# A change to a kernel

A Trainium2 kernel in raw Bass. Each change is traced through the code before it is run; then its result is given, and at the end why.

## The inputs

From the reference program:

~~~python
kernel_name = 'mk_macaron_d1_jaxref_r8_427e64'
~~~

The reference program's inputs, by name, type and shape:

~~~text
L0_attn_x: float32 [8, 1024, 128]
L0_attn_w_norm_in: float32 [128]
L0_attn_w_norm_out: float32 [128]
L0_attn_router_w1: float32 [128, 64]
L0_attn_router_w2: float32 [64, 3]
L0_attn_router_b2: float32 [3]
L0_attn_ttt_w1: float32 [128, 32]
L0_attn_ttt_b1: float32 [32]
L0_attn_ttt_w2: float32 [32, 32]
L0_attn_ttt_b2: float32 [32]
L0_attn_lambdas: float32 [8]
L0_attn_slr_wq1: float32 [128, 32]
L0_attn_slr_wq2: float32 [128, 32]
L0_attn_slr_wk1: float32 [128, 32]
L0_attn_slr_wk2: float32 [128, 32]
L0_attn_slr_wv: float32 [128, 32]
L0_attn_slr_wo: float32 [32, 128]
L0_attn_slr_lam: float32 []
L0_attn_landmarks: float32 [64, 128]
L0_attn_mix_w: float32 [256, 128]
L0_attn_bus_compress: float32 [128, 128]
L0_attn_bus_expand: float32 [128, 128]
L0_attn_bus_publish: float32 [128, 128]
L0_ffn_Wr: float32 [8, 128]
L0_ffn_Wg: float32 [8, 512, 128]
L0_ffn_Wu: float32 [8, 512, 128]
L0_ffn_Wd: float32 [8, 128, 512]
~~~

## The kernel

This version passes the check below. Parts that the changes do not touch are left out, as marked.

~~~python
from contextlib import ExitStack
import concourse.bass as bass
from concourse import mybir
ALU = mybir.AluOpType
ACT = mybir.ActivationFunctionType
AX = mybir.AxisListType
F32 = mybir.dt.float32
F32R = mybir.dt.float32r
U32 = mybir.dt.uint32
P = 128
LN_EPS = 1e-5
FP32_EPS = 1.1920929e-07
def over(ap, axis, shape):
    return ap.unsqueeze(axis).broadcast_to(shape)
def ffn_phase(nc, tag, persist, T, D, E, F, finish):
# ... lines 16 to 26 stand in the diff
    with ExitStack() as ctx:
        def sb(name, shape, dt=F32):
            return ctx.enter_context(nc.sbuf_tensor(tag + name, shape, dt))
        def sem(name):
            return nc.alloc_semaphore(tag + name)
        xn = sb("xn", [P, GT, D])
        xTh, xTl = sb("xTh", [P, 4 * P], F32R), sb("xTl", [P, 4 * P], F32R)
# ... lines 34 to 36 left out
        beats, ties = sb("beats", [P, GT * E, E]), sb("ties", [P, GT * E, E])
# ... lines 38 to 41 left out
        ends = sb("ends", [P, 5, E])
        posf = sb("posf", [P, 2 * GT])
        sidx = sb("sidx", [P, 2 * GT], U32)
        gidx = sb("gidx", [P, 2 * GT], U32)
        pos_all = sb("pos_all", [P, GROUPS * 2 * GT])
        comb_all = sb("comb_all", [P, GROUPS * 2 * GT])
        past = sb("past", [1, NT, E])
# ... lines 49 to 55 stand in the diff
        ysb = sb("ysb", [P, 2, 2, D])
        yg = sb("yg", [P, 2, GT, D])
        xw = sb("xw", [P, 2, D])
        settled = sb("settled", [P, 2])
        bst, mv = sb("bst", [P, GT, 6]), sb("mv", [P, GT, 2])
# ... lines 61 to 72 stand in the diff
        logits_ready, logits_done = sem("logits_ready"), sem("logits_done")
        shifted, exp_done = sem("shifted"), sem("exp_done")
        mask_done, ranks_ready = sem("mask_done"), sem("ranks_ready")
        chain = sem("chain")
        slots_done, experts_done = sem("slots_done"), sem("experts_done")
        scattered = sem("scattered")
        io_go = sem("io_go")
# ... lines 80 to 86 left out
        LINKS = 27
        def cut(start, size):
            return slice(start, start + size) if isinstance(start, int) else bass.ds(start, size)
        def pe_three(out, ah, al, bh, bl, first=True, last=True):
            nc.tensor.matmul(out, ah, bh, start=first, stop=False)
            nc.tensor.matmul(out, al, bh, start=False, stop=False)
            return nc.tensor.matmul(out, ah, bl, start=False, stop=last)
# ... lines 94 to 103 stand in the diff
            n = g * NT + j
            pe.wait_ge(xsl_done, n + 1)
            if not (head and j < 2):
                pe.wait_ge(relu_done, n - 1)
            ah, al, w = xsh[:, j % 2, :], xsl[:, j % 2, :], bass.ds(e * F, F)
            pe_three(psG[:, j % 2, :], ah, al, WgH[:, w], WgL[:, w]).then_inc(gate_ready, 1)
            if not (head and j < 1):
                pe.wait_ge(hid_done, n)
            pe_three(psU[:, 0, :], ah, al, WuH[:, w], WuL[:, w]).then_inc(up_ready, 1)
        def pe_hidT(pe, g, j, head):
            n = g * NT + j
            pe.wait_ge(hid_done, n + 1)
            if not (head and j < 2):
                pe.wait_ge(hl_done, n - 1)
            for f in range(FS):
                i = nc.tensor.transpose(psH[:, j % 2, f * P:f * P + P], h[:, j % 2, f * P:f * P + P], ident[:, :])
            i.then_inc(hidT, 1)
        def pe_down(pe, g, j, e, head):
# ... lines 122 to 132 stand in the diff
            nc.scalar.activation(xsh[:, j % 2, :], psT[:, 0, 0:P], ACT.Copy).then_inc(xsh_done, 1)
        def act_relu(act, g, j, head):
            n = g * NT + j
            act.wait_ge(gate_ready, n + 1)
            if not (head and j < 2):
                act.wait_ge(hid_done, n - 1)
            nc.scalar.activation(rg[:, j % 2, :], psG[:, j % 2, :], ACT.Relu).then_inc(relu_done, 1)
        def act_hh(act, g, j, head):
            n = g * NT + j
            act.wait_ge(hidT, n + 1)
            if not (head and j < 2):
                act.wait_ge(down_ready, n - 1)
            nc.scalar.activation(hh[:, j % 2, :], psH[:, j % 2, :], ACT.Copy).then_inc(hh_done, 1)
        def act_y(act, g, j, head):
            pair = j // 2
            act.wait_ge(down_ready, g * NT + j + 1)
# ... lines 149 to 154 stand in the diff
                                    ALU.subtract).then_inc(xsl_done, 1)
        def dve_hid(dve, g, j, head):
            n = g * NT + j
            dve.wait_ge(relu_done, n + 1)
            dve.wait_ge(up_ready, n + 1)
            if not (head and j < 2):
                dve.wait_ge(hidT, n - 1)
            nc.vector.tensor_tensor(h[:, j % 2, :], rg[:, j % 2, :], psU[:, 0, :], ALU.mult).then_inc(hid_done, 1)
        def dve_hl(dve, g, j):
            dve.wait_ge(hh_done, g * NT + j + 1)
            nc.vector.tensor_tensor(hl[:, j % 2, :], psH[:, j % 2, :], hh[:, j % 2, :].bitcast(F32),
                                    ALU.subtract).then_inc(hl_done, 1)
        def sp_load(sp, g, pair, head):
            q = g * PAIRS + pair
            here = (g & 1) * PAIRS + pair
# ... lines 170 to 187 stand in the diff
        def dve_norm(dve, g, start):
            if not start:
                dve.wait_ge(scattered, g * 16 * IN_FLIGHT)
            for t in range(GT):
                k = cut(g * GT + t, 1)
                i = nc.vector.tensor_scalar(xn[:, t:t + 1, :], X[:, k, :], stats[:, k, 0:1], rstd[:, k],
                                            ALU.subtract, ALU.mult)
            i.then_inc(norm_done, 1)
        def pe_normT(pe, g, c, start):
# ... lines 197 to 203 left out
            for t in range(4):
                i = nc.tensor.transpose(psR[:, 0, t * P:t * P + P], xn[:, 4 * c + t, :], ident[:, :])
            i.then_inc(normT, 1)
        def act_xTh(act, g, c):
            act.wait_ge(normT, QC * g + c + 1)
            nc.scalar.activation(xTh[:, :], psR[:, 0, :], ACT.Copy).then_inc(xTh_done, 1)
        def dve_xTl(dve, g, c):
            dve.wait_ge(xTh_done, QC * g + c + 1)
            nc.vector.tensor_tensor(xTl[:, :], psR[:, 0, :], xTh[:, :].bitcast(F32), ALU.subtract).then_inc(xTl_done, 1)
        def pe_logits(pe, g, c):
            pe.wait_ge(xTl_done, QC * g + c + 1)
            for t in range(4):
                k = slice(t * P, t * P + P)
                i = pe_three(psR[:, 0, t * E:t * E + E], xTh[:, k], xTl[:, k], WrH[:, :], WrL[:, :])
# ... lines 218 to 225 left out
        def along(row):
            return over(red[:, row, :], 2, (P, GT, E))
        def flat(t):
            return t[:, :, :].rearrange("p t e -> p (t e)")
        def dve_route(dve, g, step):
            count = [(0, 1, 4, 9, 16, 19, 24, 25, LINKS)[step]]
            upto = (0, 1, 4, 9, 16, 19, 24, 25, LINKS)[step + 1]
            def link(ins):
                count[0] += 1
                ins.then_inc(chain, 1)
                dve.wait_ge(chain, g * LINKS + count[0])
            if step == 0:
                dve.wait_ge(logits_done, QC * g + QC)
                link(nc.vector.tensor_reduce(red[:, 0, :], lg[:, :, :], AX.X, ALU.max))
                nc.vector.tensor_tensor(lg[:, :, :], lg[:, :, :], along(0), ALU.subtract).then_inc(shifted, 1)
            elif step == 1:
                dve.wait_ge(exp_done, g + 1)
                link(nc.vector.tensor_reduce(red[:, 1, :], ex[:, :, :], AX.X, ALU.add))
                link(nc.vector.reciprocal(red[:, 2, :], red[:, 1, :]))
                link(nc.vector.tensor_tensor(lg[:, :, :], ex[:, :, :], along(2), ALU.mult))
            elif step == 2:
                mine = over(flat(lg), 2, (P, GT * E, E))
                for t in range(GT):
                    other, k = lg[:, t:t + 1, :].broadcast_to((P, E, E)), slice(t * E, t * E + E)
# ... lines 250 to 256 stand in the diff
                count[0] += 1
                dve.wait_ge(mask_done, g + 1)
                dve.sem_inc(chain, 1)
            elif step == 3:
                for r, (pick, place) in enumerate(((pick1, 0.0), (pick2, 1.0))):
                    link(nc.vector.scalar_tensor_tensor(out=flat(pick), in0=flat(rank), scalar=place, in1=flat(lg),
                                                        op0=ALU.is_equal, op1=ALU.mult))
                    link(nc.vector.tensor_reduce(red[:, 3 + r, :], pick[:, :, :], AX.X, ALU.add))
                link(nc.vector.tensor_tensor(red[:, 5, :], red[:, 3, :], red[:, 4, :], ALU.add))
                link(nc.vector.tensor_scalar(red[:, 6, :], red[:, 5, :], FP32_EPS, None, ALU.add))
# ... lines 267 to 270 left out
            elif step == 4:
                dve.wait_ge(ranks_ready, g + 1)
                link(nc.vector.tensor_scalar(ends[:, 0, :], psR[:, 0, 256:256 + E], P / 2 - 0.5, 1.0 / P,
                                             ALU.add, ALU.mult))
                link(nc.vector.tensor_scalar(ends[:, 1, :], ends[:, 0, :], MAGIC, -MAGIC, ALU.add, ALU.add))
                link(nc.vector.tensor_tensor_scan(out=ends[:, 2, :], data0=persist["one8"][:, :], data1=ends[:, 1, :],
                                                  initial=0.0, op0=ALU.mult, op1=ALU.add))
            elif step == 5:
                link(nc.vector.tensor_tensor(ends[:, 3, :], ends[:, 2, :], ends[:, 1, :], ALU.subtract))
                link(nc.vector.tensor_scalar(ends[:, 4, :], ends[:, 3, :], float(P), gbase[:, 0:1], ALU.mult, ALU.add))
                link(nc.vector.tensor_tensor(slot[:, :, :], psR[:, 0, 0:GT * E].rearrange("p (t e) -> p t e", e=E),
                                             over(ends[:, 4, :], 1, (P, GT, E)), ALU.add))
# ... lines 283 to 286 left out
                for r, pick in enumerate((pick1, pick2)):
                    i = nc.vector.tensor_reduce(posf[:, r * GT:r * GT + GT], pick[:, :, :], AX.X, ALU.add)
                link(i)
            elif step == 6:
                nc.vector.tensor_copy(sidx[:, :], posf[:, :]).then_inc(slots_done, 1)
                nc.vector.tensor_scalar(pos_all[:, cut(g * 2 * GT, 2 * GT)], posf[:, :], 1.0, None, ALU.mult)
                link(nc.vector.tensor_scalar(gbase[:, :], gbase[:, :], -1.0, float(NT * P), ALU.mult, ALU.add))
            else:
                link(nc.vector.tensor_tensor(past[:, :, :], jt[:, :, :], over(ends[0:1, 2, :], 1, (1, NT, E)), ALU.is_ge))
                link(nc.vector.tensor_reduce(pastn[:, :], past[:, :, :], AX.X, ALU.add))
# ... lines 297 to 309 left out
        def pool_scatter(pool, g, start):
            pool.wait_ge(slots_done, g + 1)
            if not start:
                pool.wait_ge(scattered, g * 16 * IN_FLIGHT)
                pool.wait_ge(xsT, (g - 1) * NT + 1)
            pool.sem_inc(scatter_go, 1)
            for r in (0, 1):
                for t in range(GT):
                    k = r * GT + t
                    pool.indirect_dma_start(xsort, bass.IndirectOffsetOnAxis(ap=sidx[:, k:k + 1], axis=0),
# ... lines 320 to 323 left out
        def pool_gather(pool, g):
            pool.wait_ge(gidx_done, g + 1)
            for b in (0, 1):
                pool.wait_ge(y_stored[b], 16 * (PAIRS // 2) * (g + 1))
            pool.sem_inc(gather_go, 1)
            for t in range(GT):
                for r in (0, 1):
                    k = r * GT + t
                    pool.indirect_dma_start(yg[:, r, t, :], None, ysort,
                                            bass.IndirectOffsetOnAxis(ap=gidx[:, k:k + 1], axis=0))\
                        .then_inc(gathered[t // 4], 16)
        def dve_combine(dve, g, t):
# ... lines 336 to 340 left out
            nc.vector.scalar_tensor_tensor(out=xw[:, t % 2, :], in0=yg[:, 0, t, :], scalar=comb_all[:, cut(c, 1)],
                                           in1=X[:, k, :].rearrange("p t d -> p (t d)"),
                                           op0=ALU.mult, op1=ALU.add).then_inc(half_added, 1)
# ... lines 344 to 346 left out
            nc.vector.scalar_tensor_tensor(out=X[:, k, :].rearrange("p t d -> p (t d)"), in0=yg[:, 1, t, :],
                                           scalar=comb_all[:, cut(c + GT, 1)], in1=xw[:, t % 2, :],
                                           op0=ALU.mult, op1=ALU.add).then_inc(x_done, 1)
# ... lines 350 to 354 left out
            dve.wait_ge(bst_done, 2 * g + 2)
            nc.vector.tensor_copy(settled[:, :], bst[:, 0, 0:2])
            for t in range(GT):
                i = nc.vector.bn_aggr(mv[:, t, :], bst[:, t, :])
            i.then_inc(mv_done, 1)
            dve.wait_ge(mv_done, g + 1)
            nc.vector.tensor_scalar(stats[:, cut(g * GT, GT), :], mv[:, :, :], 1.0, None, ALU.mult)
# ... lines 362 to 367 stand in the diff
                        pe_xsT(pe, g, j + 1)
                    else:
# ... lines 370 to 385 stand in the diff
                        (pe_normT(pe, g + 1, c // 2, False) if c % 2 == 0 else pe_logits(pe, g + 1, c // 2))
                    if j == AT_RANKS:
                        pe_ranks(pe, g + 1)
        def act_group(act, g, first, last, held):
            for j in range(NT):
                if j < NT - 1:
                    act_xsh(act, g, j + 1)
                elif not last:
# ... lines 394 to 397 left out
                elif not first:
# ... lines 399 to 401 left out
                elif not first:
                    act_y(act, g - 1, NT - 2 + j, False)
                if not last:
# ... lines 405 to 409 left out
        def dve_group(dve, g, first, last, held):
            for j in range(NT):
                if j < NT - 1:
                    dve_xsl(dve, g, j + 1)
                elif not last:
                    dve_xsl(dve, g + 1, 0)
                dve_hid(dve, g, j, first)
                if j >= 1:
# ... lines 418 to 423 stand in the diff
                        dve_norm(dve, g + 1, False)
                    if 0 <= c < 2 * QC:
                        (dve_xTl(dve, g + 1, c // 2) if c % 2 == 0 else dve_logits(dve, g + 1, c // 2))
                    if AT_SOFTMAX <= j < AT_SOFTMAX + 4:
                        dve_route(dve, g + 1, j - AT_SOFTMAX)
                    if AT_RANKS <= j < AT_RANKS + 4:
# ... lines 430 to 435 left out
                    if j == NT - 1 and not finish:
                        dve_stats(dve, g - 1)
        def pool_group(pool, g, first, last, held):
            if not first:
                pool_gather(pool, g - 1)
            if not last:
# ... lines 442 to 451 stand in the diff
                    sp_store(sp, g - 1, PAIRS - 1)
            if finish and not first:
                sp_out(sp, g - 1)
        def sp_out(sp, g):
            sp.wait_ge(x_done, GT * (g + 1))
            sp.dma_start(persist["out"][:, cut(g * GT, GT), :], X[:, cut(g * GT, GT), :]).then_inc(out_done, 16)
        def over_groups(eng, body):
            held = {}
            body(eng, 0, True, False, held)
            with eng.Fori(1, GROUPS - 1) as g:
                body(eng, g, False, False, held)
            body(eng, GROUPS - 1, False, True, held)
        end = GROUPS - 1
# ... lines 465 to 471 stand in the diff
                sp.wait_ge(y_stored[b], 16 * (PAIRS // 2) * GROUPS)
            if finish:
                sp_out(sp, end)
                sp.wait_ge(out_done, 16 * GROUPS)
        @block.tensor
        def _(pe):
# ... lines 478 to 483 left out
            pe_hidT(pe, end, NT - 1, False)
            for j in (NT - 2, NT - 1):
                pe_down(pe, end, j, pe_expert(pe, end, j), False)
        @block.scalar
        def _(act):
# ... lines 489 to 493 left out
            act_hh(act, end, NT - 1, False)
            for j in (NT - 2, NT - 1):
                act_y(act, end, j, False)
        @block.vector
        def _(dve):
            nc.vector.memset(gbase[:, :], 0.0)
            nc.vector.tensor_scalar(mask[:, 0:GT * E], persist["ident"][:, 0:GT * E], 0.0, None, ALU.mult)
            dve_norm(dve, 0, True)
            for c in range(QC):
                dve_xTl(dve, 0, c)
                dve_logits(dve, 0, c)
            for step in range(8):
                dve_route(dve, 0, step)
# ... lines 507 to 512 stand in the diff
            if not finish:
                dve_stats(dve, end)
        @block.gpsimd
        def _(pool):
            pool.wait_ge(persist["cleared"][0], 16 * persist["FILLS"])
            pool.wait_ge(persist["cleared"][1], 3 * 16 * persist["FILLS"])
            pool_scatter(pool, 0, True)
            over_groups(pool, pool_group)
            pool_gather(pool, end)
def moe_constants(nc, tag, persist, ins, T, D, E, F, first):
    X, stats = persist["X"], persist["stats"]
    W = E * F
    TILES = T // P
    with ExitStack() as ctx:
        raw = [ctx.enter_context(nc.sbuf_tensor(tag + f"raw{k}", [P, W], F32)) for k in range(3)]
        wr = ctx.enter_context(nc.sbuf_tensor(tag + "wr", [P, E], F32))
        bst = ctx.enter_context(nc.sbuf_tensor(tag + "bst0", [P, TILES, 6], F32))
        in_w = [ctx.enter_context(nc.semaphore(tag + f"in_w{k}")) for k in range(3)]
        in_x = [ctx.enter_context(nc.semaphore(tag + f"in_x{k}")) for k in range(4)]
        in_wr = ctx.enter_context(nc.semaphore(tag + "in_wr"))
        high = ctx.enter_context(nc.semaphore(tag + "high"))
        bst_ready = ctx.enter_context(nc.semaphore(tag + "bst_ready"))
        made = ctx.enter_context(nc.semaphore(tag + "made"))
        tri = ctx.enter_context(nc.sbuf_tensor(tag + "tri", [P, P], F32))
# ... lines 537 to 543 stand in the diff
        def _(sp):
            sp.dma_start(wr[:, :], ins["WrT"]).then_inc(in_wr, 16)
            for k in range(4 if first else 0):
                sp.dma_start(X[:, k * Q:k * Q + Q, :], persist["x"][:, k * Q:k * Q + Q, :]).then_inc(in_x[k], 16)
            for k in range(3):
                sp.dma_start(raw[k][:, :], ins[pairs[k][2]]).then_inc(in_w[k], 16)
        @block.gpsimd
        def _(pool):
            ident, later, jti = persist["ident"], persist["later"], persist["jti"]
            nc.gpsimd.iota(jti[:, :, :], pattern=[[1, NT], [0, E]], base=0, channel_multiplier=0).then_inc(made, 1)
            nc.gpsimd.memset(ident[:, :], 0.0)
            nc.gpsimd.memset(tri[:, :], 1.0)
            nc.gpsimd.memset(persist["one8"][:, :], 1.0)
            nc.gpsimd.memset(later[:, :, :], 1.0).then_inc(made, 1)
            pool.wait_ge(made, 2)
            nc.gpsimd.affine_select(out=ident[:, :], in_=ident[:, :], compare_op=ALU.not_equal, fill=1.0,
# ... lines 560 to 569 stand in the diff
                part = rows[half * NT * P:(half + 1) * NT * P, :].rearrange("(p r) d -> p (r d)", p=P)
                for k in range(persist["FILLS"]):
                    act.dma_start(part[:, k * ZC:k * ZC + ZC], persist["zero"][:, :]).then_inc(signal, 16)
            if first:
                act.wait_ge(zeroed, 1)
                clear(persist["xsort"], 0, persist["cleared"][0])
            act.wait_ge(in_wr, 16)
# ... lines 577 to 583 stand in the diff
                clear(persist["ysort"], 1, persist["cleared"][1])
            act.wait_ge(made, 3)
            nc.scalar.activation(persist["before"][:, :], tri[:, :], ACT.Copy)
        @block.vector
        def _(dve):
            if first:
                nc.vector.memset(persist["zero"][:, :].bitcast(U32), 0).then_inc(zeroed, 1)
# ... lines 591 to 593 left out
            dve.wait_ge(made, 1)
            nc.vector.tensor_copy(persist["jt"][:, :, :], persist["jti"][:, :, :])
            dve.wait_ge(high, 1)
            nc.vector.tensor_tensor(persist["WrL"][:, :], wr[:, :], persist["WrH"][:, :].bitcast(F32), ALU.subtract)
            for k in range(4 if first else 0):
                dve.wait_ge(in_x[k], 16)
                for t in range(k * Q, k * Q + Q):
                    i = nc.vector.bn_stats(bst[:, t, :], X[:, t, :])
                i.then_inc(bst_ready, 1)
                dve.wait_ge(bst_ready, k + 1)
                for t in range(k * Q, k * Q + Q):
# ... lines 605 to 612 stand in the diff
    with ExitStack() as ctx:
        v = ctx.enter_context(nc.sbuf_tensor(tag + "v", [P, TILES], F32))
        r = ctx.enter_context(nc.sbuf_tensor(tag + "r", [P, TILES], F32))
        q = ctx.enter_context(nc.sbuf_tensor(tag + "q", [P, TILES], F32))
        link = ctx.enter_context(nc.semaphore(tag + "link"))
        block = ctx.enter_context(nc.Block(tag + "norm"))
        LINKS = 6
# ... lines 620 to 625 left out
        def _(dve):
            def root(n, out):
# ... lines 628 to 635 left out
                nc.vector.scalar_tensor_tensor(out=out, in0=v[:, :], scalar=1.5, in1=q[:, :],
                                               op0=ALU.add, op1=ALU.mult).then_inc(link, 1)
                dve.wait_ge(link, n * LINKS + 6)
            nc.vector.tensor_scalar(v[:, :], stats[:, :, 1], LN_EPS, None, ALU.add).then_inc(link, 1)
            root(0, rstd[:, :])
            if inner:
# ... lines 642 to 646 left out
                nc.vector.tensor_scalar(v[:, :], r[:, :], FP32_EPS, None, ALU.add).then_inc(link, 1)
                root(1, persist["rmsin"][:, :])
def attention_constants(nc, persist, ins):
    A = persist["attn"]
    D = ins["mixA"].shape[0]
    with ExitStack() as ctx:
        raw = ctx.enter_context(nc.sbuf_tensor("aw_raw", [P, 4 * P], F32))
# ... lines 654 to 659 left out
        high = ctx.enter_context(nc.semaphore("aw_high"))
# ... lines 661 to 665 left out
        def _(sp):
            sp.dma_start(raw[:, :], ins["wproj"]).then_inc(raw_in, 16)
            sp.dma_start(woT[:, :], ins["woT"]).then_inc(loaded, 16)
            sp.dma_start(A["mixA"][:, :], ins["mixA"]).then_inc(loaded, 16)
            sp.dma_start(A["lam"][:, :], ins["lambdas"]).then_inc(lam_in, 16)
            for n in ("mixB", "wv", "w1", "w2", "b2", "w_in", "w_out", "slam", "lm", "lmT", "compress", "publish", "expand"):
                sp.dma_start(A[n][:, :], ins[n]).then_inc(loaded, 16)
            sp.wait_ge(loaded, 16 * 15)
        @block.scalar
        def _(act):
            act.wait_ge(raw_in, 16)
            nc.scalar.activation(A["wpH"][:, :], raw[:, :], ACT.Copy).then_inc(high, 1)
# ... lines 678 to 684 left out
        def _(dve):
# ... lines 686 to 698 left out
            dve.wait_ge(high, 1)
            nc.vector.tensor_tensor(A["wpL"][:, :], raw[:, :], A["wpH"][:, :].bitcast(F32), ALU.subtract)
            dve.wait_ge(lam_in, 16)
            nc.vector.tensor_scalar(A["oml"][:, :], A["lam"][:, :], -1.0, 1.0, ALU.mult, ALU.add)
# ... lines 703 to 711 left out
def attention_phase(nc, persist, T, BATCH):
    A = persist["attn"]
    X, stats, rstd, ident = persist["X"], persist["stats"], persist["rstd"], persist["ident"]
    rmsin = persist["rmsin"]
    D, DH = 128, A["DH"]
# ... lines 717 to 723 left out
    with ExitStack() as ctx:
        def sb(name, shape, dt=F32):
            return ctx.enter_context(nc.sbuf_tensor("at_" + name, shape, dt))
        def sem(name):
            return ctx.enter_context(nc.semaphore("at_" + name))
# ... lines 729 to 794 left out
        def half(h):
            return slice(h * H, h * H + H)
        def tile_cols(t):
            return slice(t * P, t * P + P)
        def xtiles(b):
            return slice(b * TT, b * TT + TT) if isinstance(b, int) else bass.ds(b * TT, TT)
        def xtile(b, t):
            return slice(b * TT + t, b * TT + t + 1) if isinstance(b, int) else bass.ds(b * TT + t, 1)
        def pe_xT(pe, b, q, h, start):
# ... lines 804 to 806 left out
            for t in range(4):
                i = nc.tensor.transpose(psS[:, h, tile_cols(t)], xn[:, 4 * h + t, :], ident[:, :])
# ... lines 809 to 848 left out
        def act_base(act, b, q, h):
            act.wait_ge(base_ready, 2 * b + h + 1)
            nc.scalar.activation(base[:, q, 4 * h:4 * h + 4, :].rearrange("p t d -> p (t d)"), psM[:, :],
                                 ACT.Copy).then_inc(base_done, 1)
# ... lines 853 to 866 left out
        def pe_row(pe, b, g):
# ... lines 868 to 873 left out
            for t in range(4):
                i = nc.tensor.transpose(psM[0:R + 1, tile_cols(t)], A["mpad"][:, TT * m + 4 * h + t, :], ident[:, :])
            i.then_inc(row_ready, 1)
        def act_xT(act, b, q, h, start):
# ... lines 878 to 881 left out
            nc.scalar.activation(xnT[:, half(h)], psS[:, h, :], ACT.Copy, accum_out=rsum[:, h:h + 1]).then_inc(xT_done, 1)
            if h == 0 and not start:
                act.wait_ge(proj_ready, 8 * b)
            nc.scalar.activation(xnTh[:, half(h)], psS[:, h, :], ACT.Copy).then_inc(xTh_done, 1)
        def act_proj(act, b, k, start):
# ... lines 887 to 889 left out
            nc.scalar.activation(projh[0:R, k % 2, :], psS[0:R, k % 2, :], ACT.Copy).then_inc(projh_done, 1)
# ... lines 891 to 899 left out
        def act_row(act, b, q, g):
            m, h = group(g)
            act.wait_ge(row_ready, 4 * b + g + 1)
            nc.scalar.activation(A["Q"][R:R + 1, q, m, half(h)], psM[R:R + 1, :], ACT.Copy).then_inc(row_done, 1)
        def dve_y(dve, b, q, start):
            if not start:
                dve.wait_ge(r1_ready, b)
            for t in range(TT):
                k = xtile(b, t)
                i = nc.vector.tensor_scalar(Y[:, t:t + 1, :], X[:, k, :], stats[:, k, 0:1], rstd[:, k],
                                            ALU.subtract, ALU.mult)
            i.then_inc(y_done, 1)
            dve.wait_ge(y_done, b + 1)
            nc.vector.tensor_tensor(X[:, xtiles(b), :], X[:, xtiles(b), :], Y[:, :, :], ALU.add).then_inc(xr_done, 1)
# ... lines 914 to 918 left out
        def pool_xTl(pool, b, q, h):
            pool.wait_ge(xTh_done, 2 * b + h + 1)
            nc.gpsimd.tensor_tensor(xnTl[:, half(h)], xnT[:, half(h)], xnTh[:, half(h)].bitcast(F32),
                                    ALU.subtract).then_inc(xTl_done, 1)
        def dve_proj(dve, b, q, k):
# ... lines 924 to 926 left out
            nc.vector.scalar_tensor_tensor(out=A[side][0:R, q, m, half(h)], in0=projh[0:R, k % 2, :].bitcast(F32),
                                           scalar=A["sgn" + side][0:R, :], in1=psS[0:R, h, :],
                                           op0=ALU.mult, op1=ALU.add).then_inc(proj_done, 1)
# ... lines 930 to 933 left out
        def dve_ema(dve, b, start):
# ... lines 935 to 939 left out
            nc.vector.tensor_tensor_scan(out=ssmT[:, :], data0=A["lam"][:, 0:1].broadcast_to((P, SEQ)),
                                         data1=ema_in[:, :], initial=0.0, op0=ALU.mult, op1=ALU.add).then_inc(ema_done, 1)
        def dve_r1(dve, b, q):
            n = [RCH * b]
            def link(ins):
                n[0] = n[0] + 1
                ins.then_inc(rchain, 1)
                dve.wait_ge(rchain, n[0])
# ... lines 948 to 955 left out
            link(nc.vector.tensor_scalar(col[0:64, 1:2], col[0:64, 0:1], 1.0, None, ALU.add))
# ... lines 957 to 963 left out
        def dve_r2(dve, b, q):
            n = [RCH * b + 5]
            def link(ins):
                n[0] = n[0] + 1
                ins.then_inc(rchain, 1)
                dve.wait_ge(rchain, n[0])
            dve.wait_ge(r2_ready, b + 1)
            nc.vector.tensor_copy(acol[:, :], psS[0:NL, 1, 8:9])
            link(nc.vector.tensor_tensor(p3[:, 0:3], psS[:, 1, 0:3], A["b2"][:, :], ALU.add))
            link(nc.vector.tensor_reduce(p3[:, 4:5], p3[:, 0:3], AX.X, ALU.max))
            nc.vector.tensor_scalar(p3[:, 0:3], p3[:, 0:3], p3[:, 4:5], None, ALU.subtract).then_inc(r2_shift, 1)
# ... lines 975 to 977 left out
            link(nc.vector.tensor_tensor(pl[:, q, 0:1], p3[:, 1:2], p3[:, 2:3], ALU.add))
            nc.vector.scalar_tensor_tensor(out=pl[:, q, 1:2], in0=pl[:, q, 0:1], scalar=-1.0, in1=A["slam"][:, :],
                                           op0=ALU.mult, op1=ALU.mult).then_inc(r2_done, 1)
        def dve_r3(dve, b, q):
            dve.wait_ge(r3_ready, b + 1)
            dve.wait_ge(ema_done, b + 1)
            nc.vector.scalar_tensor_tensor(out=ssmT[:, SEQ - 1:SEQ], in0=psS[:, 1, 16:17], scalar=p3[:, 2:3],
                                           in1=ssmT[:, SEQ - 1:SEQ], op0=ALU.mult, op1=ALU.add).then_inc(r3_done, 1)
# ... lines 986 to 1029 left out
        def dve_mix(dve, b, q, t):
# ... lines 1031 to 1039 left out
            nc.vector.scalar_tensor_tensor(out=O[:, t, :], in0=psM[:, 0:D], scalar=coef[:, t, 0:1],
                                           in1=base[:, q, t, :], op0=ALU.mult, op1=ALU.add).then_inc(mchain, 1)
            dve.wait_ge(mchain, n + 3)
            nc.vector.scalar_tensor_tensor(out=O[:, t, :], in0=psM[:, D + 1:2 * D + 1], scalar=coef[:, t, 1:2],
                                           in1=O[:, t, :], op0=ALU.mult, op1=ALU.add).then_inc(o_done, 1)
        def dve_ms(dve, b):
            dve.wait_ge(sq_done, TT * b + TT)
            nc.vector.tensor_scalar(ms[:, :], ss[:, :], 1.0 / D, FP32_EPS, ALU.mult, ALU.add).then_inc(ms_done, 1)
# ... lines 1048 to 1056 left out
        def pe_bus(pe, b, k):
# ... lines 1058 to 1061 left out
            else:
# ... lines 1063 to 1065 left out
                elif k == 2:
# ... lines 1067 to 1070 left out
        def dve_bus(dve, b, k):
            dve.wait_ge(bus_ready, 4 * b + k + 1)
            if k == 0:
                i = nc.vector.tensor_scalar(busc[:, 0:1], psM[:, 0:1], ybus[:, :], 1.0 / SEQ, ALU.add, ALU.mult)
            elif k == 1:
# ... lines 1076 to 1079 left out
        def dve_x(dve, b):
# ... lines 1081 to 1083 left out
            nc.vector.tensor_tensor(O[:, :, :], X[:, k, :], O[:, :, :], ALU.add).then_inc(xa_done, 1)
            dve.wait_ge(xa_done, 2 * b + 1)
            dve.wait_ge(bus_ready, 4 * b + 4)
            nc.vector.tensor_tensor(O[:, :, :], O[:, :, :], psM[:, 0:D].unsqueeze(1).broadcast_to((P, TT, D)),
                                    ALU.add).then_inc(xa_done, 1)
# ... lines 1089 to 1099 left out
        def pe_turn(pe, b, q, first, last):
            for u in range(UNITS):
# ... lines 1102 to 1109 left out
                if not last:
# ... lines 1111 to 1127 left out
            if not last:
                for g in range(4):
                    pe_row(pe, b + 1, g)
        def act_turn(act, b, q, first, last):
            for u in range(UNITS):
# ... lines 1133 to 1135 left out
                if not last:
# ... lines 1137 to 1147 left out
            if not last:
                for g in range(4):
                    act_row(act, b + 1, 1 - q, g)
        def dve_turn(dve, b, q, first, last):
            for u in range(UNITS):
# ... lines 1153 to 1156 left out
                if not last:
# ... lines 1158 to 1179 left out
                if not last and u >= 8:
# ... lines 1181 to 1183 left out
        def pool_turn(pool, b, q, first, last):
            if not last:
# ... lines 1186 to 1197 left out
        end, eq = BATCH - 1, (BATCH - 1) % 2
        block = ctx.enter_context(nc.Block("at_block"))
        @block.tensor
        def _(pe):
# ... lines 1202 to 1215 left out
            for t in range(TT):
                pe_mix(pe, end, eq, t)
            for k in range(4):
                pe_bus(pe, end, k)
        @block.scalar
        def _(act):
# ... lines 1222 to 1232 left out
            for t in range(TT):
                act_sq(act, end, t)
        @block.vector
        def _(dve):
# ... lines 1237 to 1248 left out
            for t in range(TT):
                dve_mix(dve, end, eq, t)
            dve_ms(dve, end)
            dve_o2(dve, end)
            for k in range(3):
                dve_bus(dve, end, k)
            dve_x(dve, end)
        @block.gpsimd
        def _(pool):
# ... lines 1258 to 1260 left out
            pool_rr(pool, end)
def program(nc, ins, out):
    T, D = ins["x"].shape
    E = ins["WrT"].shape[1]
    F = ins["WgT"].shape[1] // E
    BATCH = ins["batches"]
# ... lines 1267 to 1269 left out
    with ExitStack() as ctx:
        def sb(name, shape, dt=F32, where=None):
            return (where or ctx).enter_context(nc.sbuf_tensor(name, shape, dt))
        persist = {
# ... lines 1274 to 1277 left out
            "ident": sb("ident", [P, P]),
# ... lines 1279 to 1281 left out
        GROUPS = 4
        GT = TILES // GROUPS
        NT = 2 * GT + E - 1
        NT += NT % 2
        NT += 2 * (NT // 2 % 2)
        slots = 2 * NT * P
        persist["GROUPS"], persist["GT"], persist["NT"], persist["ZC"] = GROUPS, GT, NT, 640
        persist["xsort"] = nc.dram_tensor("xsort", (slots, D), F32, kind="Internal").ap()
        persist["ysort"] = nc.dram_tensor("ysort", (slots, D), F32, kind="Internal").ap()
        persist["zero"] = sb("zero", [P, persist["ZC"]])
        persist["cleared"] = [ctx.enter_context(nc.semaphore(f"cleared{k}")) for k in (0, 1)]
# ... lines 1293 to 1303 stand in the diff
                moe_constants(nc, tag, persist, ins, T, D, E, F, first)
                norm_phase(nc, tag, persist, T, False)
                with nc.cleanup_on_exit():
                    ffn_phase(nc, tag, persist, T, D, E, F, not first)
        moe("ffn1_", True)
        with ExitStack() as here:
            A = {"DH": DH}
            for n in ("mixA", "mixB", "wv", "w1", "w2", "b2", "w_in", "w_out", "slam", "lm", "lmT", "compress",
                      "publish", "expand", "lambdas"):
                A["lam" if n == "lambdas" else n] = sb("a_" + n, list(ins[n].shape), F32, here)
            A["wpH"], A["wpL"] = (sb("a_" + n, [P, 4 * P], F32R, here) for n in ("wpH", "wpL"))
            A["mpad"] = sb("a_mpad", [P, 2 * SEQ // P, 3 * DH + 1], F32, here)
            A["V1"] = sb("a_V1", [P, 2, SEQ // P, DH + 1], F32, here)
            A["half"] = sb("a_half", [P, SEQ // P], F32, here)
            A["ones"] = sb("a_ones", [P, P], F32, here)
            A["Wc"] = sb("a_Wc", [P, 2 * (D + 1)], F32, here)
            A["sgnQ"], A["sgnK"], A["oml"] = (sb("a_" + n, [P, 1], F32, here) for n in ("sgnQ", "sgnK", "oml"))
            A["Q"], A["K"] = (sb("a_" + n, [P, 2, 2, SEQ], F32R, here) for n in ("Q", "K"))
# ... lines 1322 to 1326 left out
def kernel(**inputs):
# ... lines 1328 to 1333 left out
    E, F, D = g["L0_ffn_Wg"].shape
    B, S, _ = g["L0_attn_x"].shape
    def rows(a):
        return np.broadcast_to(a, (128, a.size))
    arrays = {
        "x": g["L0_attn_x"].reshape(B * S, D),
        "WrT": g["L0_ffn_Wr"].T,
        "WgT": g["L0_ffn_Wg"].transpose(2, 0, 1).reshape(D, E * F),
        "WuT": g["L0_ffn_Wu"].transpose(2, 0, 1).reshape(D, E * F),
        "WdT": g["L0_ffn_Wd"].reshape(E, D, F // 128, 128).transpose(3, 0, 2, 1).reshape(128, E * F // 128 * D),
# ... lines 1344 to 1350 left out
        "b2": rows(g["L0_attn_router_b2"]),
        "w_in": rows(g["L0_attn_w_norm_in"]),
        "w_out": rows(g["L0_attn_w_norm_out"]),
        "slam": rows(g["L0_attn_slr_lam"].reshape(1)),
# ... lines 1355 to 1362 left out
    ins = {k: nc.dram_tensor("in_" + k, v.shape, mb.dt.from_np(v.dtype), kind="ExternalInput").ap() for k, v in arrays.items()}
# ... lines 1364 to 1368 left out
~~~

## The check

Each version is built for the chip and then run in the instruction-level simulator with its race detector on. The run must end, and the outputs must be finite and agree with the reference within bounds. A version can fail by a data race, a semaphore race, a deadlock, NaN or inf, wrong values, a read of memory that it has not written, or a refusal by the build. The simulator fills memory that was never written with NaN and refuses most reads of bytes that still belong to an earlier tile.

## Change 1, to the kernel above

~~~diff
--- before.py
+++ after.py
@@ -16,11 +16,12 @@
     X, rstd, stats = persist["X"], persist["rstd"], persist["stats"]
     ident = persist["ident"]
     WrH, WrL, later = persist["WrH"], persist["WrL"], persist["later"]
-    WgH, WgL, WuH, WuL, WdH, WdL = (persist[n] for n in ("WgH", "WgL", "WuH", "WuL", "WdH", "WdL"))
+    WgH, WgL, WuH, WuL, Wd = (persist[n] for n in ("WgH", "WgL", "WuH", "WuL", "Wd"))
     before, ones_r, jt = persist["before"], persist["ones_r"], persist["jt"]
     xsort, ysort = persist["xsort"], persist["ysort"]
     GROUPS, GT, NT = persist["GROUPS"], persist["GT"], persist["NT"]
     FS = F // P
+    AHEAD = 4
     PAIRS = NT // 2
     IN_FLIGHT = 2 * GT
     MAGIC = 1.5 * 2.0 ** 23
@@ -49,7 +50,7 @@
         pastn = sb("pastn", [1, NT])
         expert = sb("expert", [1, GROUPS * NT], U32)
         gbase = sb("gbase", [P, 1])
-        xs = sb("xs", [P, 2, 2, D])
+        xs = sb("xs", [P, AHEAD, 2, D])
         xsh, xsl = sb("xsh", [P, 2, P], F32R), sb("xsl", [P, 2, P], F32R)
         rg, h = sb("rg", [P, 2, F]), sb("h", [P, 2, F])
         hh, hl = sb("hh", [P, 2, F], F32R), sb("hl", [P, 2, F], F32R)
@@ -61,12 +62,12 @@
         def bank(name, n=1):
             return ctx.enter_context(nc.psum_tensor(tag + name, [P, n, 512], F32))
         psG, psU, psH, psT, psY, psR = bank("psG", 2), bank("psU"), bank("psH", 2), bank("psT"), bank("psY"), bank("psR")
-        xs_in = [sem("xs_in0"), sem("xs_in1")]
+        xs_in = [sem(f"xs_in{k}") for k in range(AHEAD)]
         xsT, xsh_done, xsl_done = sem("xsT"), sem("xsh_done"), sem("xsl_done")
         gate_ready, up_ready = sem("gate_ready"), sem("up_ready")
         relu_done, hid_done = sem("relu_done"), sem("hid_done")
         hidT, hh_done, hl_done = sem("hidT"), sem("hh_done"), sem("hl_done")
-        down_ready, y_copied = sem("down_ready"), sem("y_copied")
+        down_ready, y_copied, y_summed = sem("down_ready"), sem("y_copied"), sem("y_summed")
         y_stored = [sem("y_stored0"), sem("y_stored1")]
         norm_done = sem("norm_done")
         normT, xTh_done, xTl_done = sem("normT"), sem("xTh_done"), sem("xTl_done")
@@ -94,10 +95,10 @@
         def pe_xsT(pe, g, j):
             n, pair = g * NT + j, j // 2
             if j % 2 == 0:
-                pe.wait_ge(xs_in[pair % 2], 16 * (g * (PAIRS // 2) + pair // 2 + 1))
+                pe.wait_ge(xs_in[pair % AHEAD], 16 * (g * (PAIRS // AHEAD) + pair // AHEAD + 1))
             if not (isinstance(n, int) and n == 0):
                 pe.wait_ge(xsl_done, n)
-            nc.tensor.transpose(psT[:, 0, 0:P], xs[:, pair % 2, j % 2, :], ident[:, :]).then_inc(xsT, 1)
+            nc.tensor.transpose(psT[:, 0, 0:P], xs[:, pair % AHEAD, j % 2, :], ident[:, :]).then_inc(xsT, 1)
         def pe_expert(pe, g, j):
             return pe.value_load(expert[0:1, cut(g * NT + j, 1)], min_val=0, max_val=E - 1)
         def pe_up(pe, g, j, e, head):
@@ -122,11 +123,15 @@
             n = g * NT + j
             pe.wait_ge(hl_done, n + 1)
             if not (head and j < 1):
-                pe.wait_ge(y_copied, n)
+                pe.wait_ge(y_summed, n)
             for f in range(FS):
-                k, w = slice(f * P, f * P + P), bass.ds(e * F + f * P, P)
-                i = pe_three(psY[:, 0, 0:D], hh[:, j % 2, k], hl[:, j % 2, k], WdH[:, w], WdL[:, w],
-                             f == 0, f == FS - 1)
+                k, w = slice(f * P, f * P + P), e * (2 * F) + f * 2 * D
+                if f == FS - 1:
+                    nc.tensor.matmul(psY[:, 0, 0:D], hl[:, j % 2, k], Wd[:, bass.ds(w, D)], start=False, stop=False)
+                i = nc.tensor.matmul(psY[:, 0, 0:2 * D], hh[:, j % 2, k], Wd[:, bass.ds(w, 2 * D)],
+                                     start=f == 0, stop=f == FS - 1)
+                if f < FS - 1:
+                    nc.tensor.matmul(psY[:, 0, 0:D], hl[:, j % 2, k], Wd[:, bass.ds(w, D)], start=False, stop=False)
             i.then_inc(down_ready, 1)
         def act_xsh(act, g, j):
             act.wait_ge(xsT, g * NT + j + 1)
@@ -149,6 +154,11 @@
             if j % 2 == 0 and not (head and j < 4):
                 act.wait_ge(y_stored[pair % 2], 16 * (g * (PAIRS // 2) + pair // 2))
             nc.scalar.activation(ysb[:, pair % 2, j % 2, :], psY[:, 0, 0:D], ACT.Copy).then_inc(y_copied, 1)
+        def dve_ysum(dve, g, j):
+            pair = j // 2
+            dve.wait_ge(y_copied, g * NT + j + 1)
+            nc.vector.tensor_tensor(ysb[:, pair % 2, j % 2, :], psY[:, 0, D:2 * D], ysb[:, pair % 2, j % 2, :],
+                                    ALU.add).then_inc(y_summed, 1)
         def dve_xsl(dve, g, j):
             dve.wait_ge(xsh_done, g * NT + j + 1)
             nc.vector.tensor_tensor(xsl[:, j % 2, :], psT[:, 0, 0:P], xsh[:, j % 2, :].bitcast(F32),
@@ -170,18 +180,17 @@
             rows = xsort.rearrange("(t p) d -> p t d", p=P)[:, cut(2 * here, 2), :]
             if pair == 0:
                 sp.wait_ge(scattered, (g + 1) * 16 * IN_FLIGHT)
-            if not (head and pair < 2):
-                sp.wait_ge(xsT, 2 * q - 2)
+            if not (head and pair < AHEAD):
+                sp.wait_ge(xsT, 2 * q - 2 * AHEAD + 2)
             sp.sem_inc(io_go, 1)
-            sp.dma_start(xs[:, pair % 2, :, :], rows)\
-                .then_inc(xs_in[pair % 2], 16)
+            sp.dma_start(xs[:, pair % AHEAD, :, :], rows).then_inc(xs_in[pair % AHEAD], 16)
         def sp_store(sp, g, pair):
             q = g * PAIRS + pair
             here = (g & 1) * PAIRS + pair
             rows = ysort.rearrange("(t p) d -> p t d", p=P)[:, cut(2 * here, 2), :]
             if pair == 0 and not (isinstance(g, int) and g < 2):
                 sp.wait_ge(gidx_done, g)
-            sp.wait_ge(y_copied, 2 * q + 2)
+            sp.wait_ge(y_summed, 2 * q + 2)
             sp.sem_inc(io_go, 1)
             sp.dma_start(rows, ysb[:, pair % 2, :, :])\
                 .then_inc(y_stored[pair % 2], 16)
@@ -250,7 +259,8 @@
                     nc.vector.tensor_tensor(beats[:, k, :], other, mine[:, k, :], ALU.is_gt)
                     i = nc.vector.tensor_tensor(ties[:, k, :], other, mine[:, k, :], ALU.is_equal)
                 link(i)
-                link(nc.vector.tensor_tensor(ties[:, :, :], ties[:, :, :], later[:, :, :], ALU.mult))
+                by_tile = ties[:, :, :].rearrange("p (t e) j -> p t e j", e=E)
+                link(nc.vector.tensor_tensor(by_tile, by_tile, over(later[:, :, :], 1, (P, GT, E, E)), ALU.mult))
                 link(nc.vector.tensor_tensor(beats[:, :, :], beats[:, :, :], ties[:, :, :], ALU.add))
                 link(nc.vector.tensor_reduce(flat(rank), beats[:, :, :], AX.X, ALU.add))
                 nc.vector.tensor_scalar(mask[:, GT * E:], flat(rank), 1.5, None, ALU.is_lt).then_inc(mask_done, 1)
@@ -362,6 +372,9 @@
         AT_CHUNK, AT_SOFTMAX, AT_RANKS = 2, 2 + 2 * QC, 2 + 2 * QC + 6
         AT_COMBINE = NT - GT - 2
         def pe_group(pe, g, first, last, held):
+            e = {}
+            if not first:
+                e[-2], e[-1] = (pe_expert(pe, g - 1, j) for j in (NT - 2, NT - 1))
             for j in range(NT):
                 if not (last and j == NT - 1):
                     if j < NT - 1:
@@ -370,16 +383,18 @@
                         pe_xsT(pe, g + 1, 0)
                 if j == 0:
                     pe.wait_ge(experts_done, g + 1)
-                e = pe_expert(pe, g, j)
-                pe_up(pe, g, j, e, first)
+                    e[0] = pe_expert(pe, g, 0)
+                pe_up(pe, g, j, e[j], first)
+                if j < NT - 1:
+                    e[j + 1] = pe_expert(pe, g, j + 1)
                 if j >= 1:
                     pe_hidT(pe, g, j - 1, first)
                 elif not first:
-                    pe_hidT(pe, g - 1, NT - 1 + 0, False)
+                    pe_hidT(pe, g - 1, NT - 1, False)
                 if j >= 2:
-                    pe_down(pe, g, j - 2, pe_expert(pe, g, j - 2), first)
+                    pe_down(pe, g, j - 2, e[j - 2], first)
                 elif not first:
-                    pe_down(pe, g - 1, NT - 2 + j, pe_expert(pe, g - 1, NT - 2 + j), False)
+                    pe_down(pe, g - 1, NT - 2 + j, e[j - 2], False)
                 if not last:
                     c = j - AT_CHUNK
                     if 0 <= c < 2 * QC:
@@ -418,6 +433,10 @@
                     dve_hl(dve, g, j - 1)
                 elif not first:
                     dve_hl(dve, g - 1, NT - 1)
+                if j >= 2:
+                    dve_ysum(dve, g, j - 2)
+                elif not first:
+                    dve_ysum(dve, g - 1, NT - 2 + j)
                 if not last:
                     c = j - AT_CHUNK
                     if j == 0:
@@ -442,10 +461,10 @@
                 pool_scatter(pool, g + 1, False)
         def sp_group(sp, g, first, last, held):
             for pair in range(PAIRS):
-                if pair < PAIRS - 1:
-                    sp_load(sp, g, pair + 1, first)
+                if pair < PAIRS - AHEAD + 1:
+                    sp_load(sp, g, pair + AHEAD - 1, first)
                 elif not last:
-                    sp_load(sp, g + 1, 0, False)
+                    sp_load(sp, g + 1, pair + AHEAD - 1 - PAIRS, False)
                 if pair >= 1:
                     sp_store(sp, g, pair - 1)
                 elif not first:
@@ -465,7 +484,8 @@
         block = ctx.enter_context(nc.Block(tag + "block"))
         @block.sync
         def _(sp):
-            sp_load(sp, 0, 0, True)
+            for pair in range(AHEAD - 1):
+                sp_load(sp, 0, pair, True)
             over_groups(sp, sp_group)
             sp_store(sp, end, PAIRS - 1)
             for b in (0, 1):
@@ -507,6 +527,8 @@
             dve_xsl(dve, 0, 0)
             over_groups(dve, dve_group)
             dve_hl(dve, end, NT - 1)
+            for j in (NT - 2, NT - 1):
+                dve_ysum(dve, end, j)
             dve_gidx(dve, end)
             for t in range(GT):
                 dve_combine(dve, end, t)
@@ -537,7 +559,11 @@
         ones0 = ctx.enter_context(nc.sbuf_tensor(tag + "ones0", [P, P], F32))
         GT, NT, ZC = persist["GT"], persist["NT"], persist["ZC"]
         zeroed = ctx.enter_context(nc.semaphore(tag + "zeroed"))
-        pairs = [("WgH", "WgL", "WgT"), ("WuH", "WuL", "WuT"), ("WdH", "WdL", "WdT")]
+        both = persist["Wd"][:, :].rearrange("p (k c d) -> p k c d", c=2, d=D)
+        pairs = [(persist["WgH"][:, :], persist["WgL"][:, :], "WgT"), (persist["WuH"][:, :], persist["WuL"][:, :], "WuT"),
+                 (both[:, :, 0, :], both[:, :, 1, :], "WdT")]
+        def whole(k):
+            return raw[k][:, :].rearrange("p (k d) -> p k d", d=D) if k == 2 else raw[k][:, :]
         Q = TILES // 4
         block = ctx.enter_context(nc.Block(tag + "setup"))
         @block.sync
@@ -560,10 +586,10 @@
                                     base=0, pattern=[[-1, P]], channel_multiplier=1)
             nc.gpsimd.affine_select(out=tri[:, :], in_=tri[:, :], compare_op=ALU.is_gt, fill=0.0,
                                     base=0, pattern=[[1, P]], channel_multiplier=-1)
-            nc.gpsimd.affine_select(out=later[:, :, :].rearrange("p (t e) j -> p t e j", e=E),
-                                    in_=later[:, :, :].rearrange("p (t e) j -> p t e j", e=E),
+            nc.gpsimd.affine_select(out=later[:, :, :],
+                                    in_=later[:, :, :],
                                     compare_op=ALU.is_gt, fill=0.0, base=0,
-                                    pattern=[[0, GT], [1, E], [-1, E]], channel_multiplier=0).then_inc(made, 1)
+                                    pattern=[[1, E], [-1, E]], channel_multiplier=0).then_inc(made, 1)
         @block.scalar
         def _(act):
             def clear(rows, half, signal):
@@ -577,7 +603,7 @@
             nc.scalar.activation(persist["WrH"][:, :], wr[:, :], ACT.Copy).then_inc(high, 1)
             for k in range(3):
                 act.wait_ge(in_w[k], 16)
-                nc.scalar.activation(persist[pairs[k][0]][:, :], raw[k][:, :], ACT.Copy).then_inc(high, 1)
+                nc.scalar.activation(pairs[k][0], whole(k), ACT.Copy).then_inc(high, 1)
             if first:
                 clear(persist["xsort"], 1, persist["cleared"][1])
                 clear(persist["ysort"], 0, persist["cleared"][1])
@@ -605,8 +631,7 @@
                     nc.vector.bn_aggr(stats[:, t, :], bst[:, t, :])
             for k in range(3):
                 dve.wait_ge(high, k + 2)
-                nc.vector.tensor_tensor(persist[pairs[k][1]][:, :], raw[k][:, :],
-                                        persist[pairs[k][0]][:, :].bitcast(F32), ALU.subtract)
+                nc.vector.tensor_tensor(pairs[k][1], whole(k), pairs[k][0].bitcast(F32), ALU.subtract)
 def norm_phase(nc, tag, persist, T, inner):
     stats, rstd = persist["stats"], persist["rstd"]
     TILES = T // P
@@ -1293,11 +1318,12 @@
         persist["FILLS"] = NT * D // persist["ZC"]
         def moe(tag, first):
             with ExitStack() as here:
-                for n in ("WgH", "WgL", "WuH", "WuL", "WdH", "WdL"):
+                for n in ("WgH", "WgL", "WuH", "WuL"):
                     persist[n] = sb(tag + n, [P, E * F], F32R, here)
+                persist["Wd"] = sb(tag + "Wd", [P, 2 * E * F], F32R, here)
                 persist["WrH"], persist["WrL"] = (sb(tag + n, [P, E], F32R, here) for n in ("WrH", "WrL"))
                 persist["before"], persist["ones_r"] = (sb(tag + n, [P, P], F32R, here) for n in ("before", "ones_r"))
-                persist["later"] = sb(tag + "later", [P, GT * E, E], F32, here)
+                persist["later"] = sb(tag + "later", [P, E, E], F32, here)
                 persist["one8"] = sb(tag + "one8", [P, E], F32, here)
                 persist["jt"] = sb(tag + "jt", [1, NT, E], F32, here)
                 persist["jti"] = sb(tag + "jti", [1, NT, E], mybir.dt.int32, here)
~~~

### Trace

1. Diff in order.
 - ffn_phase head: Wd replaces WdH/WdL; AHEAD = 4.
 - xs grows from 2 to 4 pair slots, with four xs_in semaphores and a new y_summed.
 - pe_xsT: slot and wait indices.
 - pe_down: waits y_summed, psY columns 0:2D, merged matmuls.
 - dve_ysum: new; reads psY and ysb, writes ysb.
 - sp_load and sp_store: wait values.
 - dve_route step 2: `later` broadcast over tiles.
 - pe_group: expert values kept in dict e.
 - dve_group and the vector tail: dve_ysum calls.
 - sp_group and the sync head: loads three pairs ahead.
 - moe_constants: interleaved Wd, smaller `later`, affine_select pattern.
 - moe: allocations.

2. Sizes. `psG[:, j % 2, :]` has 512 columns and is paired with rg of width F, so F = 512 and FS = 4. D = 128. `mask[:, 0:GT*E]` is filled from the 128-wide ident, so GT*E ≤ 128. The fill chunks are 640 wide and must cover NT*128 columns, so NT is a multiple of 5. E = 8 and GT = 16 give NT = 39 → 40, PAIRS = 20, FILLS = 8 and QC = 4. These values are inferred but agree with every printed constant.

3. Does PAIRS divide by AHEAD? The wait `16 * (g * (PAIRS // AHEAD) + pair // AHEAD + 1)` needs it. 20/4 = 5 exactly, so slot `pair % 4` is the same in every group. Pair 0 of g=1 waits xs_in[0] ≥ 96, its sixth load. Pair 19 of g=0 waits xs_in[3] ≥ 80, its fifth. The counts agree.

4. Load schedule. The head loads pairs 0, 1, 2. sp_group at pair=0 loads 3, still without a wait (`pair < AHEAD`). At pair=1, load q=4 waits xsT ≥ 2*4-6 = 2, so both tiles of pair 0 have been transposed out of slot 0. At pair=16, load 19 waits xsT ≥ 32, which covers pair 15. At pair=17 the else branch loads (g+1, 0), with q=20 for g=0: xsT ≥ 34, which covers pair 16, the former user of slot 0. At 18 and 19 pairs 1 and 2 follow. Group g+1 then starts at pair 3, so nothing is doubled or skipped. A slot's next DMA starts only after PE passed the previous wait on the same xs_in, so two DMAs never fill one count together.

5. Could the earlier load of (g+1, 0) hang? At SP pair 17 it waits for scattered of g+1 ahead of store 16. The scatter needs slots_done, set in route step 6 at about j=18, and on Pool it follows gather g-1. That gather needs all y_stored of g-1, whose last store SP issues at pair=0 of g. The compute engines can run on without store 16 until act_y of tile 36 (pair 18), issued at j=38. Loads through pair 19 are already issued. The gidx call site is not printed, but combine starts at AT_COMBINE = 22 and needs the gathered rows, so gidx comes before that. The scatter completes without SP.

6. xsort reuse. Scatter g overwrites the half that group g-2 read, and waits `xsT ≥ (g-1)*NT + 1`. That means every tile of g-2 has been transposed, hence its loads have landed. The deeper prefetch does not weaken this. The group's loads still follow the scattered wait in SP order.

7. pe_down. Column start is `e*(2*F) + f*2*D` = 1024e + 256f. The setup view "p (k c d)" with k = 4e+f puts H at 256k and L at 256k+128. These match, and the largest end is 7168+768+256 = 8192, the width of Wd. WdT is laid out as e, f, d, so raw as (k d) matches too.

8. Accumulation bits. f=0 issues hh with start=True over columns 0:256: bits of the bank cleared, then set on those 256. hl next adds onto 0:128. f=1 and 2 add to both; f=3 issues hl first, then hh with stop. No second start falls inside the group. The Trainium skill's PSUM page says start clears the whole bank's bits, and only one such group uses psY at a time. The result is hh*H + hl*H in 0:D and hh*L in D:2D, whose sum equals the old three products. The increment sits on the last matmul, and matmuls complete in program order. Output is 1 KiB, inside a bank.

9. psY and ysb ordering. ACT copies psY[0:D] after down_ready, then increments y_copied. DVE waits `y_copied ≥ n+1`, reads psY[D:2D] and ysb, and increments y_summed. PE's next first matmul waits y_summed ≥ n, which covers both readers. ACT touches psY again only after that next down_ready, so the two readers never meet in the bank. The add has one PSUM input, legal for VectorE. The store waits y_summed ≥ 2q+2, and ACT still waits y_stored before reusing a ysb slot.

10. Does the new DVE wait close a cycle? At iteration j DVE has issued xsl(j+1), hid(j), hl(j-1), then ysum(j-2). That waits for act_y(j-2), which waits for pe_down(j-2) in PE iteration j. PE's earlier work needs xsl(j), hid(j-1) and hl(j-2), all from DVE iteration j-1. hidT(j-1) needs hid_done for j-1. ACT before act_y needs xsT(j+1), which xsl(j+1) has already needed, and relu(j) and hidT(j-1), both free. No cycle. At the tail, act_y(38) needs the store of pair 17, issued at SP pair 18; ysum(38) and ysum(39) then run and SP's last store follows. Count per group is 40, total 160, one per tile.

11. Expert values. e[0] is read after `wait_ge(experts_done, g+1)`; e[j+1] is read after pe_up(j), behind the same wait. e[-2] and e[-1] come from group g-1's columns NT-2 and NT-1, ready since the previous group. pe_down uses e[j-2], for j=0 e[-2] and for j=1 e[-1]. Right indices. About four values are live at once; the dict keeps Python references to all of them. How the builder assigns registers is not shown; a liveness-based one needs fewer loads than before (42 against 80).

12. `later`. The old pattern had step 0 over GT, so each tile's E×E block was the same; the new buffer keeps one block. by_tile is [P,16,8,8] and the broadcast has steps 0, 8, 1: three free dims, which fits three-dimensional operands of tensor_tensor. In-place on ties is element for element. The made increment is kept.

13. Setup. ACT writes `both[:, :, 0, :]` from whole(2), both [P,32,128]; DVE waits high ≥ 4 for k=2, then writes c=1. Every byte of Wd is written, as float32r. Space: xs adds 2048 bytes, `later` drops 4096 to 256, Wd is neutral. Three semaphores are added.

14. Weighing. No fault was met. The riskiest new access is the DVE read and rewrite of ysb with psY[D:2D], closed by `dve.wait_ge(y_copied, ...)` before and `pe.wait_ge(y_summed, n)` after. What remains is register assignment for the held expert values. The forecast is a pass.

Verdict before the run: it passes the check (chance of passing: 85 in 100).

### Result

The version passed the check.

## Why change 1 passed

A near version deadlocked:

~~~text
DeadlockException: Deadlock detected!
simulate(): machine quiescent with 7 timeline(s) still parked — deadlock:
  Core 0: DVE waits for ACT, ACT waits for PE, PE waits for SP, SP waits for DVE.
  The program has branches, so an instruction said to be still to come may never run.
  Core 0: DVE is stuck at I-12556 (TensorTensor, kernel.py:164): ffn1_xsh_done (Sem120) is 40 and must be >= 41. ACT I-10878 (Activation, kernel.py:138) would add 1, but ACT is stuck at it; 79 more instructions would add to it.
[cut]
~~~

From that version to this one:

~~~diff
--- before.py
+++ after.py
@@ -464,11 +464,10 @@
                 if pair < PAIRS - AHEAD + 1:
                     sp_load(sp, g, pair + AHEAD - 1, first)
+                elif not last:
+                    sp_load(sp, g + 1, pair + AHEAD - 1 - PAIRS, False)
                 if pair >= 1:
                     sp_store(sp, g, pair - 1)
                 elif not first:
                     sp_store(sp, g - 1, PAIRS - 1)
-            if not last:
-                for pair in range(AHEAD - 1):
-                    sp_load(sp, g + 1, pair, False)
             if finish and not first:
                 sp_out(sp, g - 1)
~~~

The weakest place is the group boundary on the SP queue. At j = 39, `dve_xsl(dve, g + 1, 0)` stands before `dve_ysum(dve, g, j - 2)`. The near version's message fits tile 40: `xsh_done` "is 40 and must be >= 41", with NT = 40. That tile needs load (g+1, 0).

In the near version this load follows the whole pair loop, so it sits behind the store of pair 18, which waits `y_summed` ≥ 38. The 38th increment is ysum(37), which DVE reaches only after the xsl at which it is stuck. By the code the links are DVE on `xsh_done`, ACT on `xsT`, PE on `xs_in[0]` and SP on `y_summed`. The part of the message shown prints the four engines and the first wait, but not the last three.

Here `elif not last: sp_load(sp, g + 1, pair + AHEAD - 1 - PAIRS, False)` issues the load at pair = 17, before that iteration's store of pair 16. The store last passed is pair 15, which needs `y_summed` ≥ 32, and ysum(31) is issued at j = 33. The load's own waits are `scattered` of g+1 and `xsT` ≥ 34. Pair 2 of the next group follows the store of pair 17, which needs ysum(35), issued at j = 37.

The deciding rule comes from code order and the message: a load that DVE needs must not queue behind a store whose count DVE raises later.

On a chip. No chip run of this version is shown, and a pass in the simulator leaves that open.

The trace in hindsight. The forecast was right. Step 4 placed load (g+1, 0) at pair = 17, the line that decides the case. Step 5 tested it only against the scatter and store 16. Step 10 cleared the DVE, PE and ACT loop without following `dve_xsl(dve, g + 1, 0)` at j = 39 through SP to the `y_summed` counts its stores wait for, so the real risk was only half closed. Step 5's "about j=18" and its gidx order rest on left-out lines. The pass settles, for the simulator, the doubt about register assignment. It does not prove the inferred sizes, though the near message fits NT = 40.

To carry over. When a producer for stores is added on an engine that also consumes loads, and one queue issues both, check at the group boundary that the next group's first load is issued before any store whose count that engine raises only after using the load.
